# A change to a kernel

A Trainium2 kernel in raw Bass. Each change is traced through the code before it is run; then its result is given, and at the end why.

## The inputs

From the reference program:

~~~python
kernel_name = 'mk_adaln_d1_jaxref_r8_271a69'
~~~

The reference program's inputs, by name, type and shape:

~~~text
L0_attn_y_all: float32 [1, 2048, 128]
L0_attn_Wq: float32 [128, 128]
L0_attn_bq: float32 [128]
L0_attn_Wk: float32 [128, 128]
L0_attn_bk: float32 [128]
L0_attn_Wv: float32 [128, 128]
L0_attn_bv: float32 [128]
L0_attn_Wo: float32 [128, 128]
L0_attn_bo: float32 [128]
L0_ffn_w_router: float32 [128, 16]
L0_ffn_b_router: float32 [16]
L0_ffn_w1: float32 [512, 128]
L0_ffn_b1: float32 [512]
L0_ffn_w2: float32 [128, 512]
L0_ffn_b2: float32 [128]
L0_c: float32 [1, 128]
L0_wmod: float32 [128, 768]
~~~

## The kernel

This version passes the check below. Parts that the changes do not touch are left out, as marked.

~~~python
from contextlib import ExitStack
import concourse.bass as bass
from concourse import mybir
ALU = mybir.AluOpType
ACT = mybir.ActivationFunctionType
AX = mybir.AxisListType
F32 = mybir.dt.float32
F32R = mybir.dt.float32r
BF16 = mybir.dt.bfloat16
P = 128
GT = 4
GW = GT * P
EPS = 1e-5
FAR = -1e30
# ... lines 15 to 41 stand in the diff
    _, T, D = x_in.shape
    HID = w1_in.shape[0]
    NBLK = wr_in.shape[1]
    TOPK = NBLK // 4
    BLK = HID // NBLK
    NT = T // P
    NG = T // GW
    NH = HID // P
    PADS = 8 - TOPK
    KEYS = NBLK + PADS
    QSCALE = float(D) ** -0.5
# ... lines 53 to 61 left out
    CHUNKS = chunk_no(NG, 0, 0)
# ... lines 63 to 70 left out
    def run(plan, steps):
        for word in plan.split():
            steps[word[0]](int(word[1:]))
    with ExitStack() as ctx:
        def sb(name, shape, dt=F32):
            return ctx.enter_context(nc.sbuf_tensor(name, shape, dt))
        def sem(name):
            return ctx.enter_context(nc.semaphore(name))
        bank = [ctx.enter_context(nc.psum_tensor(f"bank{i}", [P, GW], F32)) for i in range(8)]
        score_bank = bank[0:4]
        turn_bank = bank[4:6]
        ctx_bank, misc_bank = bank[6], bank[7]
        x = sb("x", [P, NT, D])
        x1 = x
# ... lines 85 to 88 left out
        q_lo = sb("q_lo", [P, T], F32R)
# ... lines 90 to 93 left out
        probs = [sb("probs0", [P, GT, 3 * GW]), sb("probs1", [P, GT, 4 * GW])]
# ... lines 95 to 102 left out
        wq, wk, wv, wo = (sb(n, [P, P]) for n in ("wq", "wk", "wv", "wo"))
        wq_full, wk_full = sb("wq_full", [P, P]), sb("wk_full", [P, P])
        wq_hi, wk_hi, u_hi = (sb(n, [P, P], F32R) for n in ("wq_hi", "wk_hi", "u_hi"))
        wq_lo, wk_lo, u_lo = (sb(n, [P, P], F32R) for n in ("wq_lo", "wk_lo", "u_lo"))
        wv_t = sb("wv_t", [P, P])
        u_full = sb("u_full", [P, P])
# ... lines 109 to 124 stand in the diff
        mod = sb("mod", [P, 6])
        SA, CA, GA, SB_, CB, GB = range(6)
        gate = sb("gate", [P, 6])
        qk_bias = sb("qk_bias", [P, 2])
        v_bias = sb("v_bias", [P, 2])
        gbb2 = sb("gbb2", [P, 1])
        ident = sb("ident", [P, P])
# ... lines 132 to 137 stand in the diff
        b1_part = sb("b1_part", [P, HID], BF16)
        st = sb("st", [P, 2, NT, 6])
        mv = sb("mv", [P, 2, NT, 2])
        rstd = sb("rstd", [P, 2, NT])
        cmax = sb("cmax", [P, NT, NG])
# ... lines 143 to 146 left out
        logit = sb("logit", [P, GT, NBLK])
        lmax = sb("lmax", [P, GT])
        ldiff = sb("ldiff", [P, GT, NBLK])
        keys = sb("keys", [P, GT, KEYS])
        top8 = sb("top8", [P, GT, 8])
# ... lines 152 to 169 stand in the diff
        q_mm, k_mm, v_mm = sem("q_mm"), sem("k_mm"), sem("v_mm")
        q_hi_s, k_hi_s, v_hi_s = sem("q_hi_s"), sem("k_hi_s"), sem("v_hi_s")
        q_lo_s, k_lo_s, v_lo_s = sem("q_lo_s"), sem("k_lo_s"), sem("v_lo_s")
        xb_ready = sem("xb_ready")
        scored, nmax_ready, exp_done = sem("scored"), sem("nmax_ready"), sem("exp_done")
        turned, pt_hi_s = sem("turned"), sem("pt_hi_s")
# ... lines 176 to 179 left out
        hid_mm, hid_hi_s, hid_lo_s, y_mm, y_out, y_turned, res_ready = (
            sem(n) for n in ("hid_mm", "hid_hi_s", "hid_lo_s", "y_mm", "y_out", "y_turned", "res_ready"))
        x_tiles = x_in.rearrange("b (g i p) d -> g p (b i) d", p=P, i=GT)
        out_tiles = out.rearrange("b (g i p) d -> g p (b i) d", p=P, i=GT)
        col = lambda v: v.rearrange("(p o) -> p o", o=1)
        def grp(a, g):
            return a[:, g * GW:(g + 1) * GW]
        def tile(a, n):
            return a[:, n * P:(n + 1) * P]
# ... lines 189 to 206 stand in the diff
            for g in range(NG):
                sp.wait_ge(stored[g], 16)
        @block.gpsimd
        def _(pool):
            steps = [0]
            def step(ins):
                steps[0] += 1
                ins.then_inc(pool_step, 1)
                pool.wait_ge(pool_step, steps[0])
            def power(n):
                k, s = n // NG, slice(n % NG * GT, n % NG * GT + GT)
                pool.wait_ge(stats, n + 1)
# ... lines 219 to 265 stand in the diff
                if t >= RING:
# ... lines 267 to 285 stand in the diff
                    act.wait_ge(v_mm, NG)
                nc.scalar.copy(grp(h_hi, n % NG), misc_bank[:]).then_inc(h_hi_s, 1)
            def q_high(g):
                act.wait_ge(q_mm, g + 1)
                if g == 0:
                    act.wait_ge(bias_ready, 1)
# ... lines 292 to 297 stand in the diff
                nc.scalar.copy(grp(v_hi, g), ctx_bank[:]).then_inc(v_hi_s, 1)
            def exps(k):
                g, r, c = chunk_of[k]
# ... lines 301 to 308 stand in the diff
                                     score_bank[k % 4][:, 0:w], ACT.Exp, bias=nmax[:, n:n + 1],
                                     accum_out=dpart[:, n, c:c + 1]).then_inc(exp_done, 1)
            def key_high(t):
# ... lines 312 to 334 left out
            def hidden(n):
                g, m = n // NH, n % NH
                act.wait_ge(hid_mm, g * NH + m + 1)
                if g >= 1:
                    act.wait_ge(y_mm, (g - 1) * NH + m + 1)
                nc.scalar.activation(hid_hi[:, m, :], score_bank[(CHUNKS + g * NH + m) % 4][:], ACT.Relu).then_inc(hid_hi_s, 1)
            def y_copy(g):
                act.wait_ge(y_mm, NH * (g + 1))
                if g >= 1:
# ... lines 344 to 360 stand in the diff
            steps = [0]
            def step(ins):
                steps[0] += 1
                ins.then_inc(dve_step, 1)
                dve.wait_ge(dve_step, steps[0])
            def norm_stats(n):
                k, g = n // NG, n % NG
                s = slice(g * GT, (g + 1) * GT)
                if k == 0:
                    dve.wait_ge(x_in_s[g], 16)
                else:
                    dve.wait_ge(x1_ready, g + 1)
                for i in range(GT):
                    last = nc.vector.bn_stats(st[:, k, g * GT + i, :], x[:, g * GT + i, :])
                step(last)
                for i in range(GT):
                    last = nc.vector.bn_aggr(mv[:, k, g * GT + i, :], st[:, k, g * GT + i, :])
                step(last)
                nc.vector.tensor_scalar(rstd[:, k, s], mv[:, k, s, 1], EPS, None, ALU.add).then_inc(stats, 1)
            def apply(n):
                k, g = n // NG, n % NG
                dve.wait_ge(power_s, n + 1)
                if n >= 2:
                    dve.wait_ge(xt_mm, n - 1)
                for i in range(GT):
                    t = g * GT + i
# ... lines 387 to 392 stand in the diff
                                        ALU.subtract).then_inc(h_lo_s, 1)
            def qk_low(g, n, hi_s, lo_s, hi, lo):
                dve.wait_ge(hi_s, g + 1)
                nc.vector.scalar_tensor_tensor(out=grp(lo, g), in0=turn_bank[n][:], scalar=qk_bias[:, n:n + 1],
                                               in1=grp(hi, g).bitcast(F32), op0=ALU.add,
                                               op1=ALU.subtract).then_inc(lo_s, 1)
# ... lines 399 to 431 left out
            def attention_out(g):
# ... lines 433 to 440 left out
                last.then_inc(x1_ready, 1)
                norm_stats(NG + g)
            def choose(g):
                dve.wait_ge(logits_mm, g + 1)
# ... lines 445 to 451 stand in the diff
                                             ALU.subtract))
                step(nc.vector.tensor_scalar(keys[:, :, 0:NBLK], ldiff[:], UNDER, None, ALU.max))
                for i in range(GT):
                    last = nc.vector.max(top8[:, i, :], keys[:, i, :])
# ... lines 456 to 462 left out
            def hidden(n):
# ... lines 464 to 467 left out
                nc.vector.scalar_tensor_tensor(out=hid_lo[:, m, :], in0=score_bank[(CHUNKS + n) % 4][:], scalar=0.0,
                                               in1=hid_hi[:, m, :].bitcast(F32), op0=ALU.max,
                                               op1=ALU.subtract).then_inc(hid_lo_s, 1)
            def finish(g):
                dve.wait_ge(y_turned, g + 1)
                if g >= 2:
                    dve.wait_ge(stored[g - 2], 16)
# ... lines 475 to 545 stand in the diff
            mm = nc.tensor.matmul
            def three(dst, w_hi, w_lo, m_hi, m_lo, hi_wait=None, lo_wait=None, start=True, stop=True):
                if hi_wait:
                    pe.wait_ge(*hi_wait)
                mm(dst, w_hi, m_hi, start=start, stop=False)
                mm(dst, w_lo, m_hi, start=False, stop=False)
                if lo_wait:
                    pe.wait_ge(*lo_wait)
# ... lines 554 to 562 stand in the diff
                last.then_inc(xt_mm, 1)
            def project_q(g):
                pe.wait_ge(qk_w_ready, 1)
                if g >= 1:
                    pe.wait_ge(q_lo_s, g)
                three(turn_bank[0][:], wq_hi[:], wq_lo[:], grp(h_hi, g), grp(h_lo, g),
                      (h_hi_s, g + 1), (h_lo_s, g + 1)).then_inc(q_mm, 1)
            def project_k(g):
                pe.wait_ge(qk_w_ready, 2)
                if g >= 1:
                    pe.wait_ge(k_lo_s, g)
# ... lines 574 to 580 stand in the diff
                for n in range(g * GT, (g + 1) * GT):
                    last = three(tile(ctx_bank, n % GT), tile(h_hi, n), tile(h_lo, n), u_hi[:], u_lo[:])
                last.then_inc(v_mm, 1)
# ... lines 584 to 589 stand in the diff
                    pe.wait_ge(q_lo_s, g + 1)
                    pe.wait_ge(k_lo_s, g + 1)
                last = three(score_bank[k % 4][:, 0:w], tile(q_hi, t), tile(q_lo, t), k_hi[:, c * GW:c * GW + w],
                             k_lo[:, c * GW:c * GW + w], stop=(c < g))
                if c == g:
                    last = mm(score_bank[k % 4][:, w - P:w], ident_b[:], causal[:], start=False, stop=True)
# ... lines 596 to 609 left out
            def weigh(t):
# ... lines 611 to 619 left out
                three(ctx_bank[:, w:], tile(v_hi, j), tile(v_lo, j), pt_hi[:, s, w:], pt_lo[:, s, w:],
                      (pt_hi_s, t + 1), (pt_lo_pool if by_pool else pt_lo_dve, splits_before(t, by_pool) + 1),
                      start=(j == 0), stop=(j == last_j)).then_inc(pv_done, 1)
# ... lines 623 to 629 stand in the diff
                    last = nc.tensor.transpose(tile(misc_bank, i), tile(ctx_sb, i), ident[:])
                last.then_inc(ctx_turned, 1)
            def router(g):
                pe.wait_ge(h_lo_s, NG + g + 1)
# ... lines 634 to 669 left out
            def turn_y(g):
                pe.wait_ge(y_out, g + 1)
                if g == 0:
                    pe.wait_ge(ctx_out, NG)
                else:
                    pe.wait_ge(res_ready, g)
# ... lines 676 to 723 stand in the diff
        'L0_attn_Wo', 'L0_attn_bo', 'L0_ffn_w_router', 'L0_ffn_b_router', 'L0_ffn_w1', 'L0_ffn_b1', 'L0_ffn_w2',
# ... lines 725 to 744 left out
~~~

## The check

Each version is built for the chip and then run in the instruction-level simulator with its race detector on. The run must end, and the outputs must be finite and agree with the reference within bounds. A version can fail by a data race, a semaphore race, a deadlock, NaN or inf, wrong values, a read of memory that it has not written, or a refusal by the build. The simulator fills memory that was never written with NaN and refuses most reads of bytes that still belong to an earlier tile.

## Change 1, to the kernel above

~~~diff
--- before.py
+++ after.py
@@ -15,27 +15,31 @@
 RING = 6
 UNDER = -87.33
 TENSOR_PLAN = """
-s0 s1 s2 s3 s4 n3 s5 q2 s6 k2 s7 v2 s8 q3 s9 k3 s10 v3 s11 t0 s12 t1 s13 t2 t3 s14 w0 s15 w1 t4 s16 s17 t5 s18
-w2 t6 w3 t7 s19 c0 t8 s20 s21 w4 t9 w5 w6 w7 s22 t10 s23 s24 t11 n4 w8 w9 w10 w11 s25 t12 s26 s27 t13 r0 t14
-t15 w12 s28 s29 s30 s31 w13 m0 t16 t17 w14 c1 w15 s32 t18 s33 t19 s34 s35 w16 t20 t21 w17 n5 w18 t22 t23 w19
-w20 s36 s37 w21 s38 s39 w22 w23 r1 t24 t25 h0 h1 m1 h2 t26 t27 w24 w25 c2 t28 t29 w26 w27 h3 h4 t30 t31 w28
-w29 n6 t32 t33 w30 w31 t34 t35 w32 w33 t36 t37 w34 r2 t38 t39 w35 w36 w37 h5 m2 w38 w39 d0 h6 c3 h7 h8 d1 d2
-d3 d4 d5 h9 n7 h10 h11 d6 d7 r3 d8 d9 d10 y0 d11 m3 y1 h12 h13 h14 h15 d12 d13 d14 d15 y2 y3
+z1 z0 z2 n0 z4 z3 q0 n1 k0 n2 q1 s0 s1 s2 s3 k1 q2 n3 v0 s4 s5 s6 k2 s7 q3 s8 s9 v1 t0 s10 s11 k3 z5 s12 v2
+s13 t1 t2 s14 s15 v3 t3 z6 t4 t5 z7 w0 w1 w2 w3 s16 t6 s17 t7 s18 w4 z8 w5 t8 s19 s20 s21 z9 t9 t10 w6 s22 s23
+s24 c0 t11 w7 w8 s25 s26 s27 t12 t13 w9 w10 t14 t15 w11 s28 n4 s29 s30 s31 t16 w12 r0 t17 s32 s33 s34 s35 m0
+w13 t18 t19 c1 w14 w15 t20 s36 s37 t21 s38 s39 w16 w17 t22 t23 w18 w19 w20 t24 t25 h0 w21 n5 t26 w22 t27 w23
+h1 r1 t28 t29 w24 w25 w26 m1 w27 t30 t31 w28 w29 t32 t33 c2 w30 w31 t34 t35 w32 w33 h2 t36 t37 w34 n6 w35 h3
+t38 t39 r2 w36 w37 w38 w39 d0 d1 m2 d2 h4 c3 h5 h6 d3 h7 y0 d4 h8 d5 n7 h9 d6 d7 r3 y1 h10 d8 d9 h11 m3 d10
+h12 d11 h13 h14 d12 h15 d13 d14 y2 d15 y3
 """
 SCALAR_PLAN = """
-n2 e0 e1 e2 n3 e3 q2 e4 k2 e5 v2 e6 q3 e7 k3 e8 e9 v3 t0 t1 e10 e11 t2 t3 e12 e13 e14 t4 t5 e15 t6 c0 e16 e17
-t7 t8 t9 e18 e19 e20 t10 t11 n4 e21 e22 e23 c1 t12 t13 e24 e25 e26 e27 t14 t15 m0 t16 e28 t17 e29 e30 t18 e31
-t19 t20 t21 n5 t22 e32 e33 e34 e35 t23 c2 e36 e37 e38 t24 t25 e39 m1 h0 t26 t27 h1 h2 t28 t29 h3 t30 t31 n6
-t32 t33 t34 t35 t36 t37 t38 t39 m2 c3 h4 h5 h6 h7 y0 h8 h9 n7 h10 h11 y1 m3 y2 h12 h13 h14 h15 y3
+z0 z1 n0 n1 q0 k0 n2 q1 e0 e1 k1 q2 e2 n3 e3 v0 k2 e4 e5 q3 e6 e7 v1 t0 e8 k3 e9 v2 e10 e11 t1 t2 v3 t3 z2 t4
+t5 e12 e13 z3 e14 c0 t6 t7 e15 e16 e17 t8 e18 e19 e20 t9 t10 e21 e22 e23 t11 t12 t13 t14 e24 e25 e26 n4 e27 c1
+t15 t16 e28 e29 e30 e31 t17 m0 t18 t19 e32 e33 e34 e35 t20 t21 t22 t23 e36 e37 e38 t24 e39 t25 n5 t26 t27 c2
+h0 h1 t28 t29 m1 t30 t31 t32 t33 t34 t35 h2 t36 t37 n6 h3 t38 t39 c3 m2 h4 h5 h6 y0 h7 h8 n7 h9 y1 h10 h11 m3
+h12 y2 h13 h14 h15 y3
 """
 VECTOR_PLAN = """
-a3 s0 n2 s1 s2 s3 s4 n3 s5 s6 q2 s7 k2 s8 v2 s9 q3 s10 k3 s11 t0 s12 v3 s13 s14 t2 s15 s16 t4 s17 s18 t6 s19
-x0 s20 t8 s21 a4 s22 t10 s23 s24 n4 s25 s26 t12 s27 m0 s28 s29 t14 s30 s31 t16 x1 s32 t18 s33 a5 s34 t20 s35
-n5 t22 s36 s37 s38 s39 m1 t24 h0 t26 x2 t28 h1 h2 a6 t30 h3 n6 t32 t34 t36 m2 t38 h4 x3 h5 h6 a7 h7 h8 h9 n7
-h10 h11 m3 f0 f1 h12 h13 h14 h15 f2 f3
+g0 z0 a0 z1 g1 z2 g2 a1 n0 a2 z3 z6 n1 z5 g3 q0 k0 n2 s0 z12 s1 q1 a3 s2 k1 s3 q2 s4 z4 s5 n3 s6 v0 s7 q3 s8
+k2 s9 v1 s10 t0 s11 k3 s12 v2 s13 z7 s14 t2 s15 v3 z8 t4 s16 z9 s17 t6 s18 z10 s19 t8 s20 s21 z11 s22 s23 t10
+x0 s24 s25 t12 s26 s27 a4 t14 s28 s29 n4 s30 s31 t16 m0 s32 s33 s34 s35 t18 x1 s36 s37 t20 s38 s39 t22 a5 t24
+n5 t26 m1 t28 h1 h0 t30 t32 x2 t34 a6 h2 t36 n6 h3 t38 m2 x3 h4 h5 h7 a7 h6 f0 h8 n7 h9 m3 h10 f1 h11 h12 h13
+h14 h15 f2 f3
 """
 GPSIMD_PLAN = """
-t1 t3 t5 t7 p4 t9 t11 t13 t15 t17 p5 t19 t21 t23 t25 t27 t29 p6 t31 t33 t35 t37 t39 p7
+z0 z1 p0 p1 z2 p2 z3 z4 z5 z6 p3 t1 t3 t5 t7 z7 z8 z9 t9 z10 p4 t11 t13 z11 t15 z12 t17 t19 z13 p5 t21 t23 t25
+t27 t29 t31 t33 p6 t35 t37 t39 p7
 """
 def adaln_attention_sparse_ffn(nc, x_in, wq_in, bq_in, wk_in, bk_in, wv_in, bv_in, wo_in, bo_in,
                                wr_in, br_in, w1_in, b1_in, w2_in, b2_in, c_in, wmod_in, out):
@@ -109,16 +113,16 @@
         shift_wide = sb("shift_wide", [P, P])
         gbo_wide = sb("gbo_wide", [P, P])
         gbo_row = sb("gbo_row", [P, P])
-        w1 = probs[1][:, 0, 0:HID].rearrange("p (m d) -> p m d", m=NH)
-        w2 = probs[1][:, 1, 0:HID]
-        wmod = probs[1][:, 2, 0:6 * D]
+        w1 = probs[0][:, 0, GW:GW + HID].rearrange("p (m d) -> p m d", m=NH)
+        w2 = probs[0][:, 1, GW:GW + HID]
+        wmod = probs[0][:, 2, GW:GW + 6 * D]
         w1t_full = sb("w1t_full", [P, HID])
         w1t_hi, w1t_lo = sb("w1t_hi", [P, HID], F32R), sb("w1t_lo", [P, HID], F32R)
         w2t_hi, w2t_lo = sb("w2t_hi", [P, HID], F32R), sb("w2t_lo", [P, HID], F32R)
         wr = sb("wr", [P, NBLK])
         wr_full = sb("wr_full", [P, NBLK])
         wr_hi, wr_lo = sb("wr_hi", [P, NBLK], F32R), sb("wr_lo", [P, NBLK], F32R)
-        br = sb("br", [P, GT, NBLK])
+        br = sb("br", [P, NBLK])
         cols = sb("cols", [P, 6])
         BQ, BK, BV, BO, B2, C = range(6)
         silu = sb("silu", [P, 4])
@@ -132,6 +136,7 @@
         ident_b = sb("ident_b", [P, P], BF16)
         causal = sb("causal", [P, P], BF16)
         pow_half = sb("pow_half", [P, GT])
+        warm = sb("warm", [P, 2])
         pick = sb("pick", [P, HID], BF16)
         route = sb("route", [P, T], BF16)
         b1 = sb("b1", [P, HID])
@@ -152,18 +157,18 @@
         marked = sb("marked", [P, GT, KEYS])
         nmask = sb("nmask", [P, GT, NBLK], BF16)
         x_in_s = [sem(f"x_loaded{g}") for g in range(NG)]
-        mod_in_s, cols_in_s, wqk_in_s, wvo_in_s = (sem(n) for n in ("wmod_loaded", "cols_loaded", "wqk_loaded", "wvo_loaded"))
-        ffn_in_s, b1_in_s = sem("ffn_weights_loaded"), sem("b1_loaded")
-        c_in_s, b1_full_s, gate_ready = sem("c_loaded"), sem("b1_full_s"), sem("gate_ready")
+        mod_in_s, cols_in_s, wq_in_s, wk_in_s, wv_in_s, wo_in_s = (
+            sem(n) for n in ("wmod_loaded", "columns_loaded", "wq_loaded", "wk_loaded", "wv_loaded", "wo_loaded"))
+        ffn_in_s, b1_in_s, b2_in_s, c_in_s = (sem(n) for n in ("ffn_weights_loaded", "b1_loaded", "b2_loaded", "c_loaded"))
         stored = [sem(f"stored{g}") for g in range(NG)]
-        consts_made = sem("consts_made")
+        ident_made, causal_made, warm_made = sem("ident_made"), sem("causal_made"), sem("warm_made")
         silu_s, mod_mm, mod_ready, wv_turned, wv_t_ready = (sem(n) for n in ("silu_s", "mod_mm", "mod_ready", "wv_turned", "wv_t_ready"))
         u_mm, u_full_s, u_ready, rows_mm, rows_ready = (sem(n) for n in ("u_mm", "u_full_s", "u_ready", "rows_mm", "rows_ready"))
         qk_full_s, qk_w_ready, bias_mm, bias_ready, wide_ready = (
             sem(n) for n in ("qk_full_s", "qk_w_ready", "bias_mm", "bias_ready", "wide_ready"))
-        w_turned, w1t_s, w2t_hi_s, ffn_w_ready, pick_ready, b1_mm = (
-            sem(n) for n in ("w_turned", "w1t_s", "w2t_hi_s", "ffn_w_ready", "pick_ready", "b1_mm"))
-        route_ones = sem("route_ones")
+        w_turned, w1t_s, w2t_hi_s, w2t_lo_s, ffn_w_ready, pick_ready, b1_mm = (
+            sem(n) for n in ("w_turned", "w1t_s", "w2t_hi_s", "w2t_lo_s", "ffn_w_ready", "pick_ready", "b1_mm"))
+        b1_full_s, gate_ready, route_ones = sem("b1_full_s"), sem("gate_ready"), sem("route_ones")
         stats, power_s, xn_ready = sem("stats"), sem("power_s"), sem("xn_ready")
         dve_step, pool_step = sem("dve_step"), sem("pool_step")
         xt_mm, h_hi_s, h_lo_s = sem("xt_mm"), sem("h_hi_s"), sem("h_lo_s")
@@ -189,18 +194,29 @@
         block = ctx.enter_context(nc.Block())
         @block.sync
         def _(sp):
-            sp.dma_start(x[:, 0:GT, :], x_tiles[0]).then_inc(x_in_s[0], 16)
-            sp.dma_start(wq[:], wq_in).then_inc(wqk_in_s, 16)
-            sp.dma_start(wk[:], wk_in).then_inc(wqk_in_s, 16)
-            for g in range(1, NG):
-                sp.dma_start(x[:, g * GT:(g + 1) * GT, :], x_tiles[g]).then_inc(x_in_s[g], 16)
-            sp.dma_start(w1, w1_in.rearrange("(m p) d -> p m d", p=P)).then_inc(ffn_in_s, 16)
-            sp.dma_start(w2, w2_in).then_inc(ffn_in_s, 16)
-            sp.dma_start(wr[:], wr_in).then_inc(ffn_in_s, 16)
-            br_row = br_in.rearrange("(o n) -> o n", o=1)
-            for i in range(GT):
-                sp.dma_start(br[:, i, :], br_row.broadcast_to([P, NBLK])).then_inc(ffn_in_s, 16)
-            sp.dma_start(b1[:], b1_in.rearrange("(o n) -> o n", o=1).broadcast_to([P, HID])).then_inc(b1_in_s, 16)
+            def load(dst, src, done):
+                sp.dma_start(dst, src).then_inc(done, 16)
+            def load_x(g):
+                load(x[:, g * GT:(g + 1) * GT, :], x_tiles[g], x_in_s[g])
+            def on_all(v, width):
+                return v.rearrange("(o n) -> o n", o=1).broadcast_to([P, width])
+            load_x(0)
+            load(wq[:], wq_in, wq_in_s)
+            load(wk[:], wk_in, wk_in_s)
+            load(wv[:], wv_in, wv_in_s)
+            load_x(1)
+            for n, v in ((BQ, bq_in), (BK, bk_in), (BV, bv_in)):
+                load(cols[:, n:n + 1], col(v), cols_in_s)
+            load(wo[:], wo_in, wo_in_s)
+            load_x(2)
+            load(cols[:, BO:BO + 1], col(bo_in), cols_in_s)
+            load_x(3)
+            load(w1, w1_in.rearrange("(m p) d -> p m d", p=P), ffn_in_s)
+            load(w2, w2_in, ffn_in_s)
+            load(wr[:], wr_in, ffn_in_s)
+            load(br[:], on_all(br_in, NBLK), ffn_in_s)
+            load(cols[:, B2:B2 + 1], col(b2_in), b2_in_s)
+            load(b1[:], on_all(b1_in, HID), b1_in_s)
             for g in range(NG):
                 sp.wait_ge(res_ready, g + 1)
                 sp.dma_start(out_tiles[g], res[:, g % 2, :].rearrange("p (i d) -> p i d", i=GT)).then_inc(stored[g], 16)
@@ -219,47 +235,53 @@
                 pool.tensor_tensor(rstd[:, k, s], rstd[:, k, s], pow_half[:], ALU.pow).then_inc(power_s, 1)
             def low(lo, full, hi, done):
                 pool.tensor_tensor(lo[:], full[:], hi[:].bitcast(F32), ALU.subtract).then_inc(done, 1)
-            step(pool.memset(pow_half[:], -0.5))
-            power(0)
-            step(pool.memset(ident[:], 0.0))
-            step(pool.affine_select(out=ident[:], in_=ident[:], compare_op=ALU.not_equal, fill=1.0, base=0,
-                                    pattern=[[-1, P]], channel_multiplier=1))
-            pool.tensor_copy(ident_b[:], ident[:]).then_inc(consts_made, 1)
-            step(pool.memset(causal[:], 0.0))
-            pool.affine_select(out=causal[:], in_=causal[:], compare_op=ALU.is_ge, fill=FAR, base=0,
-                               pattern=[[-1, P]], channel_multiplier=1).then_inc(consts_made, 1)
-            power(1)
-            pool.wait_ge(qk_full_s, 1)
-            low(wq_lo, wq_full, wq_hi, qk_w_ready)
-            pool.wait_ge(qk_full_s, 2)
-            low(wk_lo, wk_full, wk_hi, qk_w_ready)
-            pool.wait_ge(u_full_s, 1)
-            low(u_lo, u_full, u_hi, u_ready)
-            power(2)
-            step(pool.memset(pick[:], 1.0))
-            step(pool.affine_select(out=pick[:], in_=pick[:], compare_op=ALU.is_ge, fill=0.0, base=0,
-                                    pattern=[[1, HID]], channel_multiplier=-BLK))
-            step(pool.affine_select(out=pick[:], in_=pick[:], compare_op=ALU.is_ge, fill=0.0, base=BLK - 1,
-                                    pattern=[[-1, HID]], channel_multiplier=BLK))
-            power(3)
-            pool.memset(keys[:], 1.0)
-            pool.memset(route[:], 1.0).then_inc(route_ones, 1)
-            pool.wait_ge(rows_ready, 1)
-            for g in range(NG):
-                s = slice(g * GT, (g + 1) * GT)
-                pool.wait_ge(xn_ready, g + 1)
-                pool.tensor_tensor(x[:, s, :], x[:, s, :],
-                                   gbo_row[:].rearrange("p (o d) -> p o d", o=1).broadcast_to([P, GT, D]),
-                                   ALU.add).then_inc(xb_ready, 1)
-            pool.wait_ge(xb_ready, NG)
-            pool.wait_ge(b1_full_s, 1)
-            for k, r in enumerate((32, 64, 96)):
-                a = slice(r, r + 1)
-                if k:
+            def prepare(i):
+                if i == 0:
+                    step(pool.memset(ident[:], 0.0))
+                    step(pool.affine_select(out=ident[:], in_=ident[:], compare_op=ALU.not_equal, fill=1.0, base=0,
+                                            pattern=[[-1, P]], channel_multiplier=1))
+                    pool.tensor_copy(ident_b[:], ident[:]).then_inc(ident_made, 1)
+                    step(pool.memset(pow_half[:], -0.5))
+                elif i == 1:
+                    step(pool.memset(causal[:], 0.0))
+                    pool.affine_select(out=causal[:], in_=causal[:], compare_op=ALU.is_ge, fill=FAR, base=0,
+                                       pattern=[[-1, P]], channel_multiplier=1).then_inc(causal_made, 1)
+                elif i == 2:
+                    pool.wait_ge(qk_full_s, 1)
+                    low(wq_lo, wq_full, wq_hi, qk_w_ready)
+                elif i == 3:
+                    pool.wait_ge(qk_full_s, 2)
+                    low(wk_lo, wk_full, wk_hi, qk_w_ready)
+                elif i == 4:
+                    pool.wait_ge(u_full_s, 1)
+                    low(u_lo, u_full, u_hi, u_ready)
+                elif i == 5:
+                    step(pool.memset(pick[:], 1.0))
+                    step(pool.affine_select(out=pick[:], in_=pick[:], compare_op=ALU.is_ge, fill=0.0, base=0,
+                                            pattern=[[1, HID]], channel_multiplier=-BLK))
+                    step(pool.affine_select(out=pick[:], in_=pick[:], compare_op=ALU.is_ge, fill=0.0, base=BLK - 1,
+                                            pattern=[[-1, HID]], channel_multiplier=BLK))
+                elif i == 6:
+                    pool.memset(keys[:], 1.0)
+                    pool.memset(route[:], 1.0).then_inc(route_ones, 1)
+                elif i < 7 + NG:
+                    g = i - 7
+                    s = slice(g * GT, (g + 1) * GT)
+                    pool.wait_ge(rows_ready, 1)
+                    pool.wait_ge(xn_ready, g + 1)
+                    pool.tensor_tensor(x[:, s, :], x[:, s, :],
+                                       gbo_row[:].rearrange("p (o d) -> p o d", o=1).broadcast_to([P, GT, D]),
+                                       ALU.add).then_inc(xb_ready, 1)
+                else:
+                    k = i - 7 - NG
+                    a = slice(32 + 32 * k, 33 + 32 * k)
+                    if k == 0:
+                        pool.wait_ge(b1_full_s, 1)
                     step(pool.tensor_copy(b1_part[:], b1[:]))
-                    step(pool.tensor_tensor(b1[:], b1[:], b1_part[:], ALU.subtract))
-                pool.tensor_copy(pick[a, :], b1[a, :]).then_inc(pick_ready, 1)
-                pool.wait_ge(pick_ready, k + 1)
+                    pool.tensor_copy(pick[a, :], b1_part[a, :]).then_inc(pick_ready, 1)
+                    pool.wait_ge(pick_ready, k + 1)
+                    if k < 2:
+                        step(pool.tensor_tensor(b1[:], b1[:], b1_part[:], ALU.subtract))
             def key_low(t):
                 s, w = t % RING, pt_cols[t]
                 pool.wait_ge(pt_hi_s, t + 1)
@@ -267,19 +289,26 @@
                     pool.wait_ge(pv_done, t - RING + 1)
                 pool.tensor_tensor(pt_lo[:, s, w:], pt_full[:, splits_before(t, True) % 2, w:],
                                    pt_hi[:, s, w:].bitcast(F32), ALU.subtract).then_inc(pt_lo_pool, 1)
-            run(GPSIMD_PLAN, {"p": power, "t": key_low})
+            run(GPSIMD_PLAN, {"z": prepare, "p": power, "t": key_low})
         @block.scalar
         def _(act):
             act.dma_start(cols[:, C:C + 1], c_in.rearrange("o p -> p o")).then_inc(c_in_s, 16)
             act.dma_start(wmod, wmod_in).then_inc(mod_in_s, 16)
-            act.dma_start(wv[:], wv_in).then_inc(wvo_in_s, 16)
-            act.dma_start(wo[:], wo_in).then_inc(wvo_in_s, 16)
-            for n, v in ((BQ, bq_in), (BK, bk_in), (BV, bv_in), (BO, bo_in), (B2, b2_in)):
-                act.dma_start(cols[:, n:n + 1], col(v)).then_inc(cols_in_s, 16)
-            act.wait_ge(c_in_s, 16)
-            nc.scalar.activation(silu[:, 0:1], cols[:, C:C + 1], ACT.Exp, scale=-1.0).then_inc(silu_s, 1)
-            act.wait_ge(wv_turned, 1)
-            nc.scalar.copy(wv_t[:], score_bank[1][:, 0:P]).then_inc(wv_t_ready, 1)
+            act.wait_ge(warm_made, 1)
+            nc.scalar.activation(warm[:, 1:2], warm[:, 0:1], ACT.Exp)
+            def prepare(i):
+                if i == 0:
+                    act.wait_ge(c_in_s, 16)
+                    nc.scalar.activation(silu[:, 0:1], cols[:, C:C + 1], ACT.Exp, scale=-1.0).then_inc(silu_s, 1)
+                elif i == 1:
+                    act.wait_ge(wv_turned, 1)
+                    nc.scalar.copy(wv_t[:], score_bank[1][:, 0:P]).then_inc(wv_t_ready, 1)
+                elif i == 2:
+                    act.wait_ge(w_turned, 1)
+                    nc.scalar.copy(w1t_full[:], misc_bank[:]).then_inc(w1t_s, 1)
+                elif i == 3:
+                    act.wait_ge(w_turned, 2)
+                    nc.scalar.copy(w2t_hi[:], misc_bank[:]).then_inc(w2t_hi_s, 1)
             def norm_high(n):
                 act.wait_ge(xt_mm, n + 1)
                 if n == NG:
@@ -292,6 +321,8 @@
                 nc.scalar.activation(grp(q_hi, g), turn_bank[0][:], ACT.Identity, bias=qk_bias[:, 0:1]).then_inc(q_hi_s, 1)
             def k_high(g):
                 act.wait_ge(k_mm, g + 1)
+                if g == 0:
+                    act.wait_ge(bias_ready, 1)
                 nc.scalar.activation(grp(k_hi, g), turn_bank[1][:], ACT.Identity, bias=qk_bias[:, 1:2]).then_inc(k_hi_s, 1)
             def v_high(g):
                 act.wait_ge(v_mm, g + 1)
@@ -301,8 +332,9 @@
                 n, w = g * GT + r, chunk_width(g, r, c)
                 if c == 0:
                     act.wait_ge(nmax_ready, n + 1)
-                    if r == 0 and g == 1:
+                    if r == 0 and g == 2:
                         act.wait_ge(w_turned, 2)
+                        act.wait_ge(mod_mm, 2)
                     if r == 0 and g >= 2:
                         act.wait_ge(turned, key_no(g - 1, 0))
                 nc.scalar.activation(probs[g % 2][:, r, c * GW:c * GW + w],
@@ -344,17 +376,7 @@
                     act.wait_ge(y_turned, g)
                 nc.scalar.activation(y_sb[:], turn_bank[g % 2][:], ACT.Identity, bias=gbb2[:],
                                      scale=gate[:, GB:GB + 1]).then_inc(y_out, 1)
-            norm_high(0)
-            for high in (q_high, k_high, v_high):
-                high(0)
-            norm_high(1)
-            act.wait_ge(w_turned, 1)
-            nc.scalar.copy(w1t_full[:], score_bank[0][:]).then_inc(w1t_s, 1)
-            act.wait_ge(w_turned, 2)
-            nc.scalar.copy(w2t_hi[:], score_bank[1][:]).then_inc(w2t_hi_s, 1)
-            for high in (q_high, k_high, v_high):
-                high(1)
-            run(SCALAR_PLAN, {"n": norm_high, "q": q_high, "k": k_high, "v": v_high, "e": exps, "t": key_high,
+            run(SCALAR_PLAN, {"z": prepare, "n": norm_high, "q": q_high, "k": k_high, "v": v_high, "e": exps, "t": key_high,
                               "c": ctx_copy, "m": route_copy, "h": hidden, "y": y_copy})
         @block.vector
         def _(dve):
@@ -387,6 +409,9 @@
                     last = nc.vector.tensor_scalar(xn[:, n % 2, i, :], x[:, t, :], mv[:, k, t, 0:1],
                                                    rstd[:, k, t:t + 1], ALU.subtract, ALU.mult)
                 last.then_inc(xn_ready, 1)
+            def scale_weight(w, full, hi, scale):
+                nc.vector.tensor_scalar(full[:], w[:], gate[:, CA:CA + 1], scale, ALU.mult, ALU.mult)
+                nc.vector.tensor_scalar(hi[:], w[:], gate[:, CA:CA + 1], scale, ALU.mult, ALU.mult).then_inc(qk_full_s, 1)
             def norm_low(n):
                 dve.wait_ge(h_hi_s, n + 1)
                 nc.vector.tensor_tensor(grp(h_lo, n % NG), misc_bank[:], grp(h_hi, n % NG).bitcast(F32),
@@ -445,7 +470,8 @@
                 if g == 0:
                     dve.wait_ge(route_ones, 1)
                 step(nc.vector.tensor_tensor(logit[:], misc_bank[:, 0:GT * NBLK].rearrange("p (i e) -> p i e", i=GT),
-                                             br[:], ALU.add))
+                                             br[:].rearrange("p (o e) -> p o e", o=1).broadcast_to([P, GT, NBLK]),
+                                             ALU.add))
                 step(nc.vector.tensor_reduce(lmax[:], logit[:], AX.X, ALU.max))
                 step(nc.vector.tensor_tensor(ldiff[:], logit[:],
                                              lmax[:].rearrange("p (i o) -> p i o", o=1).broadcast_to([P, GT, NBLK]),
@@ -475,71 +501,91 @@
                 nc.vector.tensor_tensor(res[:, g % 2, :], ctx_bank[:],
                                         x[:, g * GT:(g + 1) * GT, :].rearrange("p i d -> p (i d)"),
                                         ALU.add).then_inc(res_ready, 1)
-            norm_stats(0)
-            dve.wait_ge(silu_s, 1)
-            step(nc.vector.tensor_scalar(silu[:, 1:2], silu[:, 0:1], 1.0, None, ALU.add))
-            step(nc.vector.reciprocal(silu[:, 2:3], silu[:, 1:2]))
-            nc.vector.tensor_tensor(silu[:, 3:4], silu[:, 2:3], cols[:, C:C + 1], ALU.mult).then_inc(silu_s, 1)
-            apply(0)
-            norm_stats(1)
-            dve.wait_ge(mod_mm, 1)
-            nc.vector.tensor_copy(mod[:], score_bank[0][:, 0:6]).then_inc(mod_ready, 1)
-            dve.wait_ge(mod_ready, 1)
-            nc.vector.tensor_scalar(gate[:, CA:CA + 1], mod[:, CA:CA + 1], 1.0, None, ALU.add)
-            step(nc.vector.tensor_scalar(gate[:, CB:CB + 1], mod[:, CB:CB + 1], 1.0, None, ALU.add))
-            dve.wait_ge(wqk_in_s, 32)
-            for w, full, hi, scale in ((wq, wq_full, wq_hi, QSCALE), (wk, wk_full, wk_hi, 1.0)):
-                nc.vector.tensor_scalar(full[:], w[:], gate[:, CA:CA + 1], scale, ALU.mult, ALU.mult)
-                nc.vector.tensor_scalar(hi[:], w[:], gate[:, CA:CA + 1], scale, ALU.mult, ALU.mult).then_inc(qk_full_s, 1)
-            norm_low(0)
-            dve.wait_ge(bias_mm, 1)
-            dve.wait_ge(cols_in_s, 80)
-            nc.vector.tensor_scalar(qk_bias[:, 0:1], score_bank[3][:, 0:1], cols[:, BQ:BQ + 1], QSCALE, ALU.add, ALU.mult)
-            nc.vector.tensor_scalar(v_bias[:, 0:1], score_bank[3][:, 2:3], cols[:, BV:BV + 1], None, ALU.add)
-            nc.vector.tensor_scalar(qk_bias[:, 1:2], score_bank[3][:, 1:2], cols[:, BK:BK + 1], None, ALU.add).then_inc(bias_ready, 1)
-            dve.wait_ge(u_mm, 1)
-            nc.vector.tensor_scalar(u_full[:], score_bank[2][:, 0:P], gate[:, CA:CA + 1], None, ALU.mult)
-            nc.vector.tensor_scalar(u_hi[:], score_bank[2][:, 0:P], gate[:, CA:CA + 1], None, ALU.mult).then_inc(u_full_s, 1)
-            apply(1)
-            for s, sign in ((GA, SA), (GB, SB_)):
-                step(nc.vector.tensor_scalar(gate[:, sign:sign + 1], mod[:, s:s + 1], 0.0, 2.0, ALU.is_ge, ALU.mult))
-                step(nc.vector.tensor_scalar(gate[:, sign:sign + 1], gate[:, sign:sign + 1], -1.0, None, ALU.add))
-                step(nc.vector.tensor_scalar(gate[:, s:s + 1], mod[:, s:s + 1], gate[:, sign:sign + 1], 0.25,
-                                             ALU.mult, ALU.max))
-                step(nc.vector.tensor_scalar(gate[:, s:s + 1], gate[:, s:s + 1], gate[:, sign:sign + 1], None, ALU.mult))
-            nc.vector.tensor_scalar(gbb2[:], gate[:, GB:GB + 1], cols[:, B2:B2 + 1], None, ALU.mult).then_inc(gate_ready, 1)
-            for low in (low_q, low_k, low_v):
-                low(0)
-            norm_stats(2)
-            norm_low(1)
-            dve.wait_ge(bias_mm, 2)
-            step(nc.vector.tensor_scalar(v_bias[:, 1:2], score_bank[3][:, 4:5], cols[:, BO:BO + 1], gate[:, GA:GA + 1],
-                                         ALU.add, ALU.mult))
-            dve.wait_ge(consts_made, 1)
-            nc.vector.tensor_scalar(gbo_wide[:], ident[:], 0.0, v_bias[:, 1:2], ALU.mult, ALU.add)
-            nc.vector.tensor_scalar(shift_wide[:], ident[:], 0.0, mod[:, SB_:SB_ + 1], ALU.mult, ALU.add).then_inc(wide_ready, 1)
-            dve.wait_ge(w1t_s, 1)
-            nc.vector.tensor_scalar(w1t_hi[:], w1t_full[:], gate[:, CB:CB + 1], None, ALU.mult).then_inc(w1t_s, 1)
-            dve.wait_ge(w1t_s, 2)
-            nc.vector.scalar_tensor_tensor(out=w1t_lo[:], in0=w1t_full[:], scalar=gate[:, CB:CB + 1],
-                                           in1=w1t_hi[:].bitcast(F32), op0=ALU.mult, op1=ALU.subtract)
-            dve.wait_ge(w2t_hi_s, 1)
-            nc.vector.tensor_tensor(w2t_lo[:], score_bank[1][:], w2t_hi[:].bitcast(F32), ALU.subtract)
-            nc.vector.tensor_scalar(wr_full[:], wr[:], gate[:, CB:CB + 1], None, ALU.mult)
-            step(nc.vector.tensor_scalar(wr_hi[:], wr[:], gate[:, CB:CB + 1], None, ALU.mult))
-            nc.vector.tensor_tensor(wr_lo[:], wr_full[:], wr_hi[:].bitcast(F32), ALU.subtract).then_inc(ffn_w_ready, 1)
-            apply(2)
-            dve.wait_ge(rows_mm, 1)
-            nc.vector.tensor_copy(gbo_row[:], score_bank[2][:, P:2 * P]).then_inc(rows_ready, 1)
-            nc.vector.tensor_tensor(br[:], br[:], score_bank[2][:, 2 * P:2 * P + NBLK].rearrange("p (o e) -> p o e", o=1)
-                                    .broadcast_to([P, GT, NBLK]), ALU.add).then_inc(rows_ready, 1)
-            for low in (low_q, low_k, low_v):
-                low(1)
-            dve.wait_ge(b1_mm, 1)
-            dve.wait_ge(b1_in_s, 16)
-            nc.vector.tensor_tensor(b1[:], b1[:], score_bank[3][:], ALU.add).then_inc(b1_full_s, 1)
-            norm_stats(3)
-            run(VECTOR_PLAN, {"a": apply, "n": norm_low, "q": low_q, "k": low_k, "v": low_v, "s": row_max,
+            def prepare(i):
+                if i == 0:
+                    dve.wait_ge(silu_s, 1)
+                    step(nc.vector.tensor_scalar(silu[:, 1:2], silu[:, 0:1], 1.0, None, ALU.add))
+                    step(nc.vector.reciprocal(silu[:, 2:3], silu[:, 1:2]))
+                    nc.vector.tensor_tensor(silu[:, 3:4], silu[:, 2:3], cols[:, C:C + 1], ALU.mult).then_inc(silu_s, 1)
+                elif i == 1:
+                    dve.wait_ge(mod_mm, 1)
+                    nc.vector.tensor_copy(mod[:, 0:2], score_bank[0][:, 0:2]).then_inc(mod_ready, 1)
+                    step(nc.vector.tensor_scalar(gate[:, CA:CA + 1], score_bank[0][:, CA:CA + 1], 1.0, None, ALU.add))
+                elif i == 2:
+                    dve.wait_ge(wq_in_s, 16)
+                    scale_weight(wq, wq_full, wq_hi, QSCALE)
+                elif i == 3:
+                    dve.wait_ge(wk_in_s, 16)
+                    scale_weight(wk, wk_full, wk_hi, 1.0)
+                elif i == 4:
+                    nc.vector.tensor_scalar(gate[:, CB:CB + 1], mod[:, CB:CB + 1], 1.0, None, ALU.add)
+                    for s, sign in ((GA, SA), (GB, SB_)):
+                        last = nc.vector.tensor_scalar(gate[:, sign:sign + 1], mod[:, s:s + 1], 0.0, 2.0,
+                                                       ALU.is_ge, ALU.mult)
+                    step(last)
+                    for s, sign in ((GA, SA), (GB, SB_)):
+                        last = nc.vector.tensor_scalar(gate[:, sign:sign + 1], gate[:, sign:sign + 1], -1.0, None, ALU.add)
+                    step(last)
+                    for s, sign in ((GA, SA), (GB, SB_)):
+                        last = nc.vector.tensor_scalar(gate[:, s:s + 1], mod[:, s:s + 1], gate[:, sign:sign + 1], 0.25,
+                                                       ALU.mult, ALU.max)
+                    step(last)
+                    for s, sign in ((GA, SA), (GB, SB_)):
+                        last = nc.vector.tensor_scalar(gate[:, s:s + 1], gate[:, s:s + 1], gate[:, sign:sign + 1], None,
+                                                       ALU.mult)
+                    step(last)
+                    dve.wait_ge(b2_in_s, 16)
+                    nc.vector.tensor_scalar(gbb2[:], gate[:, GB:GB + 1], cols[:, B2:B2 + 1], None,
+                                            ALU.mult).then_inc(gate_ready, 1)
+                elif i == 12:
+                    dve.wait_ge(mod_mm, 2)
+                    nc.vector.tensor_copy(mod[:, 2:6], ctx_bank[:, 2:6]).then_inc(mod_ready, 1)
+                    dve.wait_ge(mod_ready, 2)
+                elif i == 5:
+                    dve.wait_ge(bias_mm, 1)
+                    dve.wait_ge(cols_in_s, 64)
+                    nc.vector.tensor_scalar(qk_bias[:, 0:1], score_bank[3][:, 0:1], cols[:, BQ:BQ + 1], QSCALE,
+                                            ALU.add, ALU.mult)
+                    nc.vector.tensor_scalar(v_bias[:, 0:1], score_bank[3][:, 2:3], cols[:, BV:BV + 1], None, ALU.add)
+                    nc.vector.tensor_scalar(qk_bias[:, 1:2], score_bank[3][:, 1:2], cols[:, BK:BK + 1], None,
+                                            ALU.add).then_inc(bias_ready, 1)
+                elif i == 6:
+                    dve.wait_ge(u_mm, 1)
+                    nc.vector.tensor_scalar(u_full[:], score_bank[2][:, 0:P], gate[:, CA:CA + 1], None, ALU.mult)
+                    nc.vector.tensor_scalar(u_hi[:], score_bank[2][:, 0:P], gate[:, CA:CA + 1], None,
+                                            ALU.mult).then_inc(u_full_s, 1)
+                elif i == 7:
+                    dve.wait_ge(bias_mm, 2)
+                    step(nc.vector.tensor_scalar(v_bias[:, 1:2], misc_bank[:, 0:1], cols[:, BO:BO + 1],
+                                                 gate[:, GA:GA + 1], ALU.add, ALU.mult))
+                    dve.wait_ge(ident_made, 1)
+                    nc.vector.tensor_scalar(gbo_wide[:], ident[:], 0.0, v_bias[:, 1:2], ALU.mult, ALU.add)
+                    nc.vector.tensor_scalar(shift_wide[:], ident[:], 0.0, mod[:, SB_:SB_ + 1], ALU.mult,
+                                            ALU.add).then_inc(wide_ready, 1)
+                elif i == 8:
+                    dve.wait_ge(w1t_s, 1)
+                    step(nc.vector.tensor_scalar(w1t_hi[:], w1t_full[:], gate[:, CB:CB + 1], None, ALU.mult))
+                    nc.vector.scalar_tensor_tensor(out=w1t_lo[:], in0=w1t_full[:], scalar=gate[:, CB:CB + 1],
+                                                   in1=w1t_hi[:].bitcast(F32), op0=ALU.mult, op1=ALU.subtract)
+                elif i == 9:
+                    dve.wait_ge(w2t_hi_s, 1)
+                    nc.vector.tensor_tensor(w2t_lo[:], misc_bank[:], w2t_hi[:].bitcast(F32),
+                                            ALU.subtract).then_inc(w2t_lo_s, 1)
+                    dve.wait_ge(ffn_in_s, 64)
+                    nc.vector.tensor_scalar(wr_full[:], wr[:], gate[:, CB:CB + 1], None, ALU.mult)
+                    step(nc.vector.tensor_scalar(wr_hi[:], wr[:], gate[:, CB:CB + 1], None, ALU.mult))
+                    nc.vector.tensor_tensor(wr_lo[:], wr_full[:], wr_hi[:].bitcast(F32),
+                                            ALU.subtract).then_inc(ffn_w_ready, 1)
+                elif i == 10:
+                    dve.wait_ge(rows_mm, 1)
+                    nc.vector.tensor_tensor(br[:], br[:], misc_bank[:, P:P + NBLK], ALU.add)
+                    nc.vector.tensor_copy(gbo_row[:], misc_bank[:, 0:P]).then_inc(rows_ready, 1)
+                elif i == 11:
+                    dve.wait_ge(b1_mm, 1)
+                    dve.wait_ge(b1_in_s, 16)
+                    nc.vector.tensor_tensor(b1[:], b1[:], misc_bank[:], ALU.add).then_inc(b1_full_s, 1)
+            nc.vector.memset(warm[:, 0:1], 0.0).then_inc(warm_made, 1)
+            run(VECTOR_PLAN, {"z": prepare, "g": norm_stats, "a": apply, "n": norm_low, "q": low_q, "k": low_k, "v": low_v, "s": row_max,
                               "t": key_low, "x": attention_out, "m": choose, "h": hidden, "f": finish})
         @block.tensor
         def _(pe):
@@ -554,9 +600,11 @@
                 return mm(dst, w_hi, m_lo, start=False, stop=stop)
             def turn_norm(n):
                 pe.wait_ge(xn_ready, n + 1)
-                if 1 <= n < NG:
+                if n == 0:
+                    pe.wait_ge(ident_made, 1)
+                elif n < NG:
                     pe.wait_ge(h_lo_s, n)
-                elif n >= NG:
+                else:
                     pe.wait_ge(x1_ready, n - NG + 1)
                 for i in range(GT):
                     last = nc.tensor.transpose(tile(misc_bank, i), xn[:, n % 2, i, :], ident[:])
@@ -574,7 +622,9 @@
                 three(turn_bank[1][:], wk_hi[:], wk_lo[:], grp(h_hi, g), grp(h_lo, g),
                       (h_hi_s, g + 1), (h_lo_s, g + 1)).then_inc(k_mm, 1)
             def project_v(g):
-                pe.wait_ge(u_ready, 1)
+                if g == 0:
+                    pe.wait_ge(u_ready, 1)
+                    pe.wait_ge(mod_ready, 2)
                 pe.wait_ge(h_lo_s, g + 1)
                 if g >= 1:
                     pe.wait_ge(v_lo_s, g)
@@ -584,6 +634,14 @@
             def score(k):
                 g, r, c = chunk_of[k]
                 w, t = chunk_width(g, r, c), g * GT + r
+                if k == 0:
+                    pe.wait_ge(causal_made, 1)
+                elif k == 1:
+                    pe.wait_ge(wv_t_ready, 1)
+                elif k == 2:
+                    pe.wait_ge(u_full_s, 1)
+                elif k == 3:
+                    pe.wait_ge(bias_ready, 1)
                 if k >= 4:
                     pe.wait_ge(exp_done, k - 3)
                 if c == 0 and r == 0:
@@ -623,7 +681,7 @@
             def turn_context(g):
                 pe.wait_ge(ctx_out, g + 1)
                 if g == 0:
-                    pe.wait_ge(h_lo_s, NG)
+                    pe.wait_ge(b1_full_s, 1)
                 else:
                     pe.wait_ge(route_ready, g)
                 for i in range(GT):
@@ -676,48 +734,56 @@
                 for i in range(GT):
                     last = nc.tensor.transpose(tile(ctx_bank, i), tile(y_sb, i), ident[:])
                 last.then_inc(y_turned, 1)
-            pe.wait_ge(consts_made, 1)
-            pe.wait_ge(wvo_in_s, 32)
-            nc.tensor.transpose(score_bank[1][:, 0:P], wv[:], ident[:]).then_inc(wv_turned, 1)
-            pe.wait_ge(silu_s, 2)
-            pe.wait_ge(mod_in_s, 16)
-            for n in range(6):
-                last = mm(score_bank[0][:, n:n + 1], tile(wmod, n), silu[:, 3:4], start=True, stop=True)
-            last.then_inc(mod_mm, 1)
-            turn_norm(0)
-            pe.wait_ge(wv_t_ready, 1)
-            mm(score_bank[2][:, 0:P], wv_t[:], wo[:], start=True, stop=True).then_inc(u_mm, 1)
-            pe.wait_ge(mod_ready, 1)
-            pe.wait_ge(wqk_in_s, 32)
-            for n, w in enumerate((wq, wk, wv)):
-                last = mm(score_bank[3][:, n:n + 1], w[:], mod[:, SA:SA + 1], start=True, stop=True)
-            last.then_inc(bias_mm, 1)
-            for project in (project_q, project_k, project_v):
-                project(0)
-            turn_norm(1)
-            pe.wait_ge(bias_ready, 1)
-            mm(score_bank[3][:, 4:5], wo[:], v_bias[:, 0:1], start=True, stop=True).then_inc(bias_mm, 1)
-            pe.wait_ge(ffn_in_s, 16 * (3 + GT))
-            for m in range(NH):
-                last = nc.tensor.transpose(tile(score_bank[0], m), w1[:, m, :], ident[:])
-            last.then_inc(w_turned, 1)
-            for m in range(NH):
-                last = nc.tensor.transpose(tile(score_bank[1], m), tile(w2, m), ident[:])
-            last.then_inc(w_turned, 1)
-            for project in (project_q, project_k, project_v):
-                project(1)
-            pe.wait_ge(wide_ready, 1)
-            pe.wait_ge(u_full_s, 1)
-            mm(score_bank[2][:, P:2 * P], gbo_wide[:], ident[:], start=True, stop=True)
-            mm(score_bank[2][:, 2 * P:2 * P + NBLK], shift_wide[:], wr[:], start=True, stop=True).then_inc(rows_mm, 1)
-            pe.wait_ge(w1t_s, 1)
-            mm(score_bank[3][:], shift_wide[:], w1t_full[:], start=True, stop=True).then_inc(b1_mm, 1)
-            turn_norm(2)
-            pe.wait_ge(ffn_w_ready, 1)
-            pe.wait_ge(rows_ready, 2)
-            pe.wait_ge(b1_full_s, 1)
-            pe.wait_ge(consts_made, 2)
-            run(TENSOR_PLAN, {"n": turn_norm, "q": project_q, "k": project_k, "v": project_v, "s": score,
+            def turn_weight(w):
+                for m in range(NH):
+                    last = nc.tensor.transpose(tile(misc_bank, m), w(m), ident[:])
+                last.then_inc(w_turned, 1)
+            def modulate(dst, lo, hi):
+                for n in range(lo, hi):
+                    last = mm(dst[:, n:n + 1], tile(wmod, n), silu[:, 3:4], start=True, stop=True)
+                last.then_inc(mod_mm, 1)
+            def prepare(i):
+                if i == 0:
+                    pe.wait_ge(ident_made, 1)
+                    pe.wait_ge(wv_in_s, 16)
+                    nc.tensor.transpose(score_bank[1][:, 0:P], wv[:], ident[:]).then_inc(wv_turned, 1)
+                elif i == 1:
+                    pe.wait_ge(silu_s, 2)
+                    pe.wait_ge(mod_in_s, 16)
+                    modulate(score_bank[0], 0, 2)
+                elif i == 2:
+                    modulate(ctx_bank, 2, 6)
+                elif i == 3:
+                    pe.wait_ge(wo_in_s, 16)
+                    pe.wait_ge(wv_t_ready, 1)
+                    mm(score_bank[2][:, 0:P], wv_t[:], wo[:], start=True, stop=True).then_inc(u_mm, 1)
+                elif i == 4:
+                    pe.wait_ge(mod_ready, 1)
+                    pe.wait_ge(wq_in_s, 16)
+                    pe.wait_ge(wk_in_s, 16)
+                    pe.wait_ge(wv_in_s, 16)
+                    for n, w in enumerate((wq, wk, wv)):
+                        last = mm(score_bank[3][:, n:n + 1], w[:], mod[:, SA:SA + 1], start=True, stop=True)
+                    last.then_inc(bias_mm, 1)
+                elif i == 5:
+                    pe.wait_ge(bias_ready, 1)
+                    pe.wait_ge(h_lo_s, NG)
+                    mm(misc_bank[:, 0:1], wo[:], v_bias[:, 0:1], start=True, stop=True).then_inc(bias_mm, 1)
+                elif i == 6:
+                    pe.wait_ge(ffn_in_s, 64)
+                    pe.wait_ge(wide_ready, 1)
+                    turn_weight(lambda m: w1[:, m, :])
+                elif i == 7:
+                    pe.wait_ge(w1t_s, 1)
+                    turn_weight(lambda m: tile(w2, m))
+                elif i == 8:
+                    pe.wait_ge(w2t_lo_s, 1)
+                    mm(misc_bank[:, 0:P], gbo_wide[:], ident[:], start=True, stop=True)
+                    mm(misc_bank[:, P:P + NBLK], shift_wide[:], wr[:], start=True, stop=True).then_inc(rows_mm, 1)
+                elif i == 9:
+                    pe.wait_ge(rows_ready, 1)
+                    mm(misc_bank[:], shift_wide[:], w1t_full[:], start=True, stop=True).then_inc(b1_mm, 1)
+            run(TENSOR_PLAN, {"z": prepare, "n": turn_norm, "q": project_q, "k": project_k, "v": project_v, "s": score,
                               "t": turn_keys, "w": weigh, "c": turn_context, "r": router, "m": turn_mask,
                               "h": hidden, "d": down, "y": turn_y})
 _INS = ['L0_attn_y_all', 'L0_attn_Wq', 'L0_attn_bq', 'L0_attn_Wk', 'L0_attn_bk', 'L0_attn_Wv', 'L0_attn_bv',
~~~

### Trace

1. The diff, hunk by hunk.
 - Five plan strings: the order per engine, with setup folded in as `z` steps.
 - `w1`, `w2`, `wmod` move from `probs[1]` columns 0 up to `probs[0]` columns `GW` up. `br` shrinks to `[P, NBLK]`.
 - `warm` is added.
 - Semaphores: `wqk_in_s`/`wvo_in_s` split into four, `consts_made` split in two, and `b2_in_s`, `w2t_lo_s`, `warm_made` added.
 - Sync DMAs are reordered. GpSimd, scalar, vector and tensor setup becomes `prepare(i)`.
 - `exps` waits at `g == 2` and adds `mod_mm` 2. `k_high`, `turn_norm`, `project_v`, `score`, `turn_context` get new waits.
 - `choose` broadcasts `br`. Weight turns, the rows and b1 go to `misc_bank`; modulation columns 2:6 go to `ctx_bank`.

2. Aliased weights. NG = 4, GW = 512, CHUNKS = 4+8+12+16 = 40. `misc_bank` as `w1t_full`'s source makes HID 512. `wmod` spans 512 to 1280, and `probs0` has 1536 columns, so it fits. Does group 0 overwrite it? e0 to e3 have c = 0 and write columns below 512. Group 1 uses `probs[1]`. Group 2 starts at e12, and it waits `w_turned` 2 and `mod_mm` 2, which follow the last PE reads of all three. The overlap is guarded.

3. Load counts. `ffn_in_s` gets w1, w2, wr, br = 64, matching both waits. `cols_in_s` gets BQ, BK, BV, BO = 64, matching vector z5. B2 has its own semaphore, awaited in z4. C has `c_in_s`. Each of wq, wk, wv, wo is awaited at 16 before its first read. Every count agrees.

4. Start-up order. Vector `memset` of `warm` releases scalar; scalar z0 gives `silu_s` 1, vector z0 gives 2, tensor z1 gives `mod_mm` 1. Tensor z0 waits `ident_made`, then z2, n0 (vector a0, GpSimd p0), z4 (`mod_ready` 1) and z3 (`wv_t_ready`). q0 needs `qk_w_ready` 1: GpSimd z2 after vector z2, which precedes g2, while GpSimd p2 follows z2. k0 needs GpSimd z3 after p2, fed by g2. Scalar q0 needs `bias_ready` from vector z5, after n1, whose scalar half precedes q0. No cycle.

5. Could tensor v0 block on `mod_ready` 2? Vector z12 stands after s0 and tensor s0 stands before v0. `mod_mm` 2 comes from tensor z2. The read of `ctx_bank` in z12 therefore precedes v0's write.

6. Score banks. Bank 0 was read in vector z1, and score(0) also follows q_lo/k_lo of group 0 by its `q_lo_s` and `k_lo_s` waits. Banks 1, 2, 3 are covered by `wv_t_ready`, `u_full_s`, `bias_ready`; each vector increment sits on the last reader of its bank. These reuses are ordered.

7. The `misc_bank` chain. z5 waits `h_lo_s` 4, after both n3 readers. z6 waits `wide_ready`, after z7's read. z7 waits `w1t_s` 1. z8 waits `w2t_lo_s`, behind both copies of w2. z9 waits `rows_ready`, incremented on the later of the two readers in z10. turn_context(0) waits `b1_full_s`. The two matmuls of z8 both start a group, but the PSUM page says that clears bits, not data, and neither accumulates. The chain holds.

8. Middle of the plan: tensor `s15 v3 t3 z6 t4 t5 z7 w0 w1 w2 w3 s16`. z6 needs vector z7, after s13; tensor s13 is earlier. Scalar z2 precedes t4, and e12 waits for z7 on tensor, which needs only z2. s16 needs exp 12, and vector z9 after s16 needs scalar z3, after e13. z8 on tensor stands after s18. GpSimd z7 waits vector z10, not the reverse. No closed loop.

9. Removed tensor waits: `ffn_w_ready`, `rows_ready` 2, `b1_full_s`, `consts_made` 2. `rows_ready` in z9 follows vector z9 and z10 in vector's queue, so `wr_lo`, `w1t_lo`, `br` are behind it. `causal_made` is taken at score(0). The GpSimd b1 pieces: row 32 receives `b1_part`, then the remainder is formed, the same values as before. In `three`, hi and lo operands are unchanged.

10. Tensor t0 now runs before k3; the waits of `turn_keys` on `turn_bank` are left out, so this is not settled here.

11. Are the consumer indices still in order on each queue? Scalar's h run is monotone. Vector's is not: `m1 t28 h1 h0` and `h4 h5 h7 a7 h6 f0 h8`. Each vector `hidden(n)` does only `.then_inc(hid_lo_s, 1)`, a plain count. After h1 the count is 1 though slot m = 0 is unwritten; after h0 to h5 and h7 it is 7 though h6 (slot m = 2) is not done.

12. The first swap: tensor d0 stands after w38. w38 needs `pt_lo_dve` of t38, and vector t38 stands after h0, h1, h2, h3. So d0 to d3 cannot meet the hole. That swap is harmless.

13. The second swap: tensor runs `h7 y0 d4 h8 d5 n7 h9 d6 d7 r3 y1`. The lines of `down` are left out, but `hid_lo_s` is a single count. A per-group threshold does not fit either: d8 stands before h11, whose slot would belong to that group. A per-item threshold makes d6 wait for 7. That is met by h7's increment. Does another wait put h6 before d6? n7 waits `xn_ready` 8, from a7, which is before h6; its `x1_ready` 4 is earlier still. h9's score bank 1 was last read by h5. f0, which follows h6, is seen by tensor through r3's `h_lo_s` 8 and through `res_ready` at y1, both after d6. d7's count 8 is also after d6. Nothing printed orders vector h6's write of `hid_lo[:, 2, :]` before tensor d6's read of it.

14. Does h6 usually finish in time? Between a7 and d6's lo matmul tensor has n7, h9 and two hi matmuls, so values would often be right. Engines are independent streams joined only by semaphores, as the Trainium skill's overview page says, so timing is not an order; a detector working from waits would report it.

15. Weighing: setup, aliasing and bank reuse close. The fault ranked first is the unordered h6 write against d6's read of `hid_lo`, a data race at group 1. What remains uncertain is the left-out wait in `down` and whether the detector credits a count already at 8. The forecast is a data race, with modest confidence.

Verdict before the run: it fails with a data race (chance of passing: 42 in 100).

### Result

The version failed with a data race.

~~~text
RaceCondition: Single-core race (core 0)
READ(q_lo) without proper synchronization with prior op WRITE(q_lo) which is DVE instruction #304, but this READ is only synchronized with DVE instructions through #303.
Prior Instruction I-1094 : DVE TensorScalarPtr wait:S[y_mm]>=3 out=[dt.float32r@q_lo_set+1024:[[2048, 128], [1, 512]]] in=[dt.float32@bank2_set:[[512, 128], [1, 512]], 0, dt.float32@q_hi_set+1024:[[2048, 128], [1, 512]]] op0=AluOpType.max reverse0=False op1=AluOpType.subtract reverse1=False apply_transpose=False is_tensor_scalar_addr=False is_scalar_tensor_tensor=True is_tensor_tensor_scan=False negate_second_output=False  update:S[hid_lo_s]++1
Current Instruction I-2137 :  PE Matmult wait:S[hid_lo_s]>=7 out=[dt.float32@bank5_set:[[512, 128], [1, 512]]] in=[dt.float32r@q_lo_set+1024:[[2048, 128], [1, 512]], dt.float32r@w2t_hi_set+256:[[512, 128], [1, 128]]] start_tensor_calc=False stop_tensor_calc=False tile_size=(128, 128) tile_position=(0, 0)  update:S[y_mm]++1
Prior Instruction Traceback:
  File 
~~~

## Trying a fix

Steps 11 and 13 found this. I-1094 is vector h6 (`y_mm` 3, offset 1024, slot m = 2); I-2137 is tensor d6, released at `hid_lo_s` 7 by h7. In the fix each `hidden` increment is to mean its own index, so `VECTOR_PLAN` gets h6 before h7, and likewise h0 before h1.

~~~diff
--- before.py
+++ after.py
@@ -35,5 +35,5 @@
 k2 s9 v1 s10 t0 s11 k3 s12 v2 s13 z7 s14 t2 s15 v3 z8 t4 s16 z9 s17 t6 s18 z10 s19 t8 s20 s21 z11 s22 s23 t10
 x0 s24 s25 t12 s26 s27 a4 t14 s28 s29 n4 s30 s31 t16 m0 s32 s33 s34 s35 t18 x1 s36 s37 t20 s38 s39 t22 a5 t24
-n5 t26 m1 t28 h1 h0 t30 t32 x2 t34 a6 h2 t36 n6 h3 t38 m2 x3 h4 h5 h7 a7 h6 f0 h8 n7 h9 m3 h10 f1 h11 h12 h13
+n5 t26 m1 t28 h0 h1 t30 t32 x2 t34 a6 h2 t36 n6 h3 t38 m2 x3 h4 h5 h6 a7 h7 f0 h8 n7 h9 m3 h10 f1 h11 h12 h13
 h14 h15 f2 f3
 """
~~~

With h0 to h15 ascending on vector, count 7 includes h6 and the reported read is ordered. The new risk is a deadlock. Tensor h6 and d2, which feed vector h6, stand before n7, the consumer of a7; scalar h6 precedes n7 too. Vector h7 stays before f0, and its producers do not need f0. h0 is fed before h1. No count or space changes. A later fault hidden behind this report remains possible. Chance of passing: 86 in 100.

The patched version passed the check.

The run confirms that the build and the simulator accept the ascending order; it says nothing beyond the check, and the patched version was not run on a chip. The patch cures the fault by moving h6 ahead of a7 and h7, and adds no wait. It gives up only the changed order of four vector items. The `h0 h1` hunk was not tested alone, and step 12 found the swap it mends harmless, so its need is not proven.

## Why change 1 failed

The deciding rule comes from the code's single count and from the overview page of the Trainium skill: engines synchronize only through semaphores, and a wait for a count of n + 1 covers item n only if item n is among the producer's first n + 1 increments.

Before the change the vector plan had `h0 t26 x2 t28 h1 h2` and `h4 x3 h5 h6 a7 h7`, so h6 was the seventh increment. A chip can be harmed: `d6` could use what h2 left in that slot (not run).

The trace in hindsight. The forecast was right, and by the true cause. Step 11 decided it by counting `hid_lo_s` as 7 before h6; step 13 followed that to `d6` and showed that neither `n7`, `h9` nor f0 orders the pair.

One step is false in a count: step 1 speaks of five plan strings, and the diff changes four; nothing later rests on it.

Step 13 inferred the wait in `down`, whose lines are left out; the message's `S[hid_lo_s]>=7` settles it. Step 15's doubt about the detector crediting a count already at 8 is answered as far as the message goes: it credits the read only through #303, and the count at that moment is not printed. Step 14's "values would often be right" was a guess and remains not run.

Step 10 rested on left-out lines; the first message does not reach it, but the patched version, with the same tensor plan, passed the check.

To carry over. When per-engine plans are reordered and a wait counts increments from one semaphore, check that the producer's plan issues the items in the index order the thresholds assume, or that another wait orders the displaced item before its reader, as step 12 found for `h0`; otherwise a later item can satisfy an earlier item's wait.
